# Setup of the transposed weights on the Scalar engine: order of the PSUM evacuation and its wait on the Vector engine

A Trainium2 kernel in raw Bass, reviewed for correctness before it was run.

## The reference

~~~python
import numpy as np
import jax
import jax.numpy as jnp
def _softmax(x, axis=-1):
    return jax.nn.softmax(x, axis=axis)
def _gelu(x):
    return jax.nn.gelu(x, approximate=True)
def _silu(x):
    return jax.nn.silu(x)
def _sigmoid(x):
    return jax.nn.sigmoid(x)
def _layernorm(x, axis=-1, eps=1e-05):
    m = jnp.mean(x, axis=axis, keepdims=True)
    v = jnp.var(x, axis=axis, keepdims=True)
    return (x - m) / jnp.sqrt(v + eps)
def _scatter_add(tgt, idx, src, axis=0):
    return tgt.at[idx].add(src)
def _segment_sum(src, seg, n):
    return jax.ops.segment_sum(src, seg, n)
kernel_name = 'mk_seq_preln_d1_jaxref_r8_008e20'
def setup_inputs(seed: int=0):
    np.random.seed(seed)
    _w = jnp.asarray
    def _L0_attn_setup():
        import jax, jax.numpy as jnp
        from jax import lax
        import numpy as np
        DIM = 128
        HIDDEN = 256
        DSTATE = 16
        DRANK = 64
        K = 4
        N, T = (2, 128)
        def _s6_forward(x, W_in, conv_w, conv_b, W_gate, W_delta, delta_bias, A_log, D, W_out):
            uo = x @ W_in.T
            u, o = (uo[..., :HIDDEN], uo[..., HIDDEN:])
            uc = lax.conv_general_dilated(u.transpose(0, 2, 1), conv_w, (1,), [(K - 1, 0)], feature_group_count=HIDDEN, dimension_numbers=('NCH', 'OIH', 'NCH'))
            u = jax.nn.silu((uc + conv_b[None, :, None]).transpose(0, 2, 1))
            g = u @ W_gate.T
            delta_lo = g[..., :DRANK]
            b = g[..., DRANK:DRANK + DSTATE]
            c = g[..., DRANK + DSTATE:]
            delta = jax.nn.softplus(delta_lo @ W_delta.T + delta_bias)
            A = -jnp.exp(A_log)
            def step(h, inp):
                d_t, u_t, b_t, c_t = inp
                forget = jnp.exp(A * d_t[..., None])
                h = forget * h + (d_t * u_t)[..., None] * b_t[:, None, :]
                y_t = jnp.einsum('nhs,ns->nh', h, c_t)
                return (h, y_t)
            h0 = jnp.zeros((x.shape[0], HIDDEN, DSTATE), x.dtype)
            xs = (delta.transpose(1, 0, 2), u.transpose(1, 0, 2), b.transpose(1, 0, 2), c.transpose(1, 0, 2))
            _, ys = lax.scan(step, h0, xs)
            y = ys.transpose(1, 0, 2) + D * u
            y = y * jax.nn.sigmoid(o) * o
            return y @ W_out.T
        key = jax.random.key(seed)
        ks = jax.random.split(key, 8)
        x = jax.random.normal(ks[0], (N, T, DIM), jnp.float32)
        s_in = DIM ** (-0.5)
        W_in = jax.random.uniform(ks[1], (2 * HIDDEN, DIM), jnp.float32, -s_in, s_in)
        s_h = HIDDEN ** (-0.5)
        W_gate = jax.random.uniform(ks[2], (DRANK + 2 * DSTATE, HIDDEN), jnp.float32, -s_h, s_h)
        s_d = DRANK ** (-0.5)
        W_delta = jax.random.uniform(ks[3], (HIDDEN, DRANK), jnp.float32, -s_d, s_d)
        W_out = jax.random.uniform(ks[4], (DIM, HIDDEN), jnp.float32, -s_h, s_h)
        s_k = K ** (-0.5)
        conv_w = jax.random.uniform(ks[5], (HIDDEN, 1, K), jnp.float32, -s_k, s_k)
        conv_b = jax.random.uniform(ks[6], (HIDDEN,), jnp.float32, -s_k, s_k)
        dt_max, dt_min = (np.log(0.1), np.log(0.001))
        dt = jnp.exp(jax.random.uniform(ks[7], (HIDDEN,), jnp.float32) * (dt_max - dt_min) + dt_min)
        dt = jnp.clip(dt, 0.0001)
        delta_bias = dt + jnp.log(-jnp.expm1(-dt))
        A_log = jnp.broadcast_to(jnp.log(jnp.arange(1, DSTATE + 1, dtype=jnp.float32)), (HIDDEN, DSTATE)).copy()
        D = jnp.ones((HIDDEN,), jnp.float32)
        return dict(x=x, W_in=W_in, conv_w=conv_w, conv_b=conv_b, W_gate=W_gate, W_delta=W_delta, delta_bias=delta_bias, A_log=A_log, D=D, W_out=W_out)
    _L0_attn_in = _L0_attn_setup()
    def _L0_ffn_setup():
        import jax, jax.numpy as jnp
        import numpy as np
        B, S, D = (1, 256, 128)
        E, K, F = (8, 2, 176)
        NS = 2
        SCALE = 2.5
        def _swiglu_mlp(x, wg, wu, wd):
            return jax.nn.silu(x @ wg) * (x @ wu) @ wd
        key = jax.random.key(seed)
        ks = jax.random.split(key, 8)
        s = 0.02
        return {'hidden_states': jax.random.normal(ks[0], (B, S, D), jnp.float32), 'gate_w': jax.random.normal(ks[1], (E, D), jnp.float32) * s, 'w_gate': jax.random.normal(ks[2], (E, D, F), jnp.float32) * s, 'w_up': jax.random.normal(ks[3], (E, D, F), jnp.float32) * s, 'w_down': jax.random.normal(ks[4], (E, F, D), jnp.float32) * s, 'sw_gate': jax.random.normal(ks[5], (D, F * NS), jnp.float32) * s, 'sw_up': jax.random.normal(ks[6], (D, F * NS), jnp.float32) * s, 'sw_down': jax.random.normal(ks[7], (F * NS, D), jnp.float32) * s}
    _L0_ffn_in = _L0_ffn_setup()
    _d = {'L0_attn_x': _L0_attn_in['x'], 'L0_attn_W_in': _L0_attn_in['W_in'], 'L0_attn_conv_w': _L0_attn_in['conv_w'], 'L0_attn_conv_b': _L0_attn_in['conv_b'], 'L0_attn_W_gate': _L0_attn_in['W_gate'], 'L0_attn_W_delta': _L0_attn_in['W_delta'], 'L0_attn_delta_bias': _L0_attn_in['delta_bias'], 'L0_attn_A_log': _L0_attn_in['A_log'], 'L0_attn_D': _L0_attn_in['D'], 'L0_attn_W_out': _L0_attn_in['W_out'], 'L0_ffn_gate_w': _L0_ffn_in['gate_w'], 'L0_ffn_w_gate': _L0_ffn_in['w_gate'], 'L0_ffn_w_up': _L0_ffn_in['w_up'], 'L0_ffn_w_down': _L0_ffn_in['w_down'], 'L0_ffn_sw_gate': _L0_ffn_in['sw_gate'], 'L0_ffn_sw_up': _L0_ffn_in['sw_up'], 'L0_ffn_sw_down': _L0_ffn_in['sw_down']}
    _x0 = _d['L0_attn_x']
    _d['L0_attn_x'] = jax.random.normal(jax.random.fold_in(jax.random.key(seed), 1), (32, 256, 128), dtype=_x0.dtype)
    del _x0
    return _d
def reference(L0_attn_x, L0_attn_W_in, L0_attn_conv_w, L0_attn_conv_b, L0_attn_W_gate, L0_attn_W_delta, L0_attn_delta_bias, L0_attn_A_log, L0_attn_D, L0_attn_W_out, L0_ffn_gate_w, L0_ffn_w_gate, L0_ffn_w_up, L0_ffn_w_down, L0_ffn_sw_gate, L0_ffn_sw_up, L0_ffn_sw_down):
    def _L0_attn_ref(x, W_in, conv_w, conv_b, W_gate, W_delta, delta_bias, A_log, D, W_out):
        import jax, jax.numpy as jnp
        from jax import lax
        import numpy as np
        DIM = 128
        HIDDEN = 256
        DSTATE = 16
        DRANK = 64
        K = 4
        N, T = (2, 128)
        def _s6_forward(x, W_in, conv_w, conv_b, W_gate, W_delta, delta_bias, A_log, D, W_out):
            uo = x @ W_in.T
            u, o = (uo[..., :HIDDEN], uo[..., HIDDEN:])
            uc = lax.conv_general_dilated(u.transpose(0, 2, 1), conv_w, (1,), [(K - 1, 0)], feature_group_count=HIDDEN, dimension_numbers=('NCH', 'OIH', 'NCH'))
            u = jax.nn.silu((uc + conv_b[None, :, None]).transpose(0, 2, 1))
            g = u @ W_gate.T
            delta_lo = g[..., :DRANK]
            b = g[..., DRANK:DRANK + DSTATE]
            c = g[..., DRANK + DSTATE:]
            delta = jax.nn.softplus(delta_lo @ W_delta.T + delta_bias)
            A = -jnp.exp(A_log)
            def step(h, inp):
                d_t, u_t, b_t, c_t = inp
                forget = jnp.exp(A * d_t[..., None])
                h = forget * h + (d_t * u_t)[..., None] * b_t[:, None, :]
                y_t = jnp.einsum('nhs,ns->nh', h, c_t)
                return (h, y_t)
            h0 = jnp.zeros((x.shape[0], HIDDEN, DSTATE), x.dtype)
            xs = (delta.transpose(1, 0, 2), u.transpose(1, 0, 2), b.transpose(1, 0, 2), c.transpose(1, 0, 2))
            _, ys = lax.scan(step, h0, xs)
            y = ys.transpose(1, 0, 2) + D * u
            y = y * jax.nn.sigmoid(o) * o
            return y @ W_out.T
        return _s6_forward(x, W_in, conv_w, conv_b, W_gate, W_delta, delta_bias, A_log, D, W_out)
    def _L0_ffn_ref(hidden_states, gate_w, w_gate, w_up, w_down, sw_gate, sw_up, sw_down):
        import jax, jax.numpy as jnp
        import numpy as np
        B, S, D = (1, 256, 128)
        E, K, F = (8, 2, 176)
        NS = 2
        SCALE = 2.5
        def _swiglu_mlp(x, wg, wu, wd):
            return jax.nn.silu(x @ wg) * (x @ wu) @ wd
        identity = hidden_states
        x = hidden_states.reshape(-1, hidden_states.shape[-1])
        T = x.shape[0]
        logits = x.astype(jnp.float32) @ gate_w.astype(jnp.float32).T
        scores = jax.nn.softmax(logits, axis=-1)
        topk_w, topk_i = jax.lax.top_k(scores, K)
        topk_w = topk_w / (topk_w.sum(-1, keepdims=True) + 1e-20) * SCALE
        combine = jnp.zeros((T, E), jnp.float32).at[jnp.arange(T)[:, None], topk_i].set(topk_w)
        g = jax.nn.silu(jnp.einsum('td,edf->etf', x, w_gate)) * jnp.einsum('td,edf->etf', x, w_up)
        expert_out = jnp.einsum('etf,efd->etd', g, w_down)
        y = jnp.einsum('te,etd->td', combine, expert_out).astype(x.dtype)
        y = y.reshape(identity.shape)
        return y + _swiglu_mlp(identity, sw_gate, sw_up, sw_down)
    x = L0_attn_x
    x = x + _L0_attn_ref(_layernorm(x, axis=-1), L0_attn_W_in, L0_attn_conv_w, L0_attn_conv_b, L0_attn_W_gate, L0_attn_W_delta, L0_attn_delta_bias, L0_attn_A_log, L0_attn_D, L0_attn_W_out)
    x = x + _L0_ffn_ref(_layernorm(x, axis=-1), L0_ffn_gate_w, L0_ffn_w_gate, L0_ffn_w_up, L0_ffn_w_down, L0_ffn_sw_gate, L0_ffn_sw_up, L0_ffn_sw_down)
    return x
_drawn_inputs = setup_inputs
def setup_inputs(seed=0):
    import zlib
    import numpy as np
    out = dict(_drawn_inputs(seed))
    spreads = {'L0_attn_D': (1.0, 0.6)}
    factors = {'L0_attn_W_gate': 8.0,
     'L0_attn_W_delta': 8.0,
     'L0_attn_delta_bias': 8.0,
     'L0_attn_A_log': 8.0,
     'L0_ffn_gate_w': 5.296,
     'L0_ffn_w_gate': 4.663,
     'L0_ffn_w_up': 4.622,
     'L0_ffn_w_down': 4.622,
     'L0_ffn_sw_gate': 5.855,
     'L0_ffn_sw_up': 5.833,
     'L0_ffn_sw_down': 5.844}
    for name, (base, spread) in spreads.items():
        noise = np.random.default_rng([zlib.crc32(name.encode()), seed]).standard_normal(out[name].shape)
        drawn = base * np.exp(spread * noise) if base else spread * noise
        out[name] = jnp.asarray(drawn.astype(out[name].dtype))
    for name, factor in factors.items():
        out[name] = (out[name] * factor).astype(out[name].dtype)
    return out
~~~

## The kernel before

This version failed with a data race:

~~~text
PsumBankConflict: PSUM bank conflict (core 0): Activation READ(work0_ps) and the earlier DVE READ(work0_ps) both use PSUM bank 4, partitions 0-31, and nothing orders them: the earlier instruction is DVE instruction #30 and engine Activation is only synchronized with DVE instructions through #22. Two engines may not access one 2048-byte PSUM bank within the same 32-partition quadrant at the same time, reads included and whether or not their bytes overlap (here partitions 0-127 on DVE and 0-127 on Activation): the bank is one single-ported RAM per partition and the hardware does not arbitrate. On trn2 the NEFF runs to completion and NRT reports TRAINIUM_NC_ERROR_TYPE_PSUM_COLLISION (NRT_EXEC_COMPLETED_WITH_ERR, code 1004), a colliding read can return corrupted data and a colliding Activation or DVE write is mostly dropped; measured for every pairing of a PE write, an Activation read or write and a DVE read or write in one block, clean across quadrants and across banks. Order the two with a semaphore wait, or put them on different banks. (neuron-cc's scheduler fences such pairs, in a pass concourse does not run; Tile serializes the accesses to each PSUM bank.)
Prior Instruction I-6243 : DVE TensorCopy out=[dt.float32r@router_part0_set:[[8, 128], [1, 8]]] in=[dt.float32@work0_ps_set:[[512, 128], [1, 8]]]  update:S[weights_ready]++1
[cut]
~~~

Parts that the change does not touch are left out, as marked.

~~~python
import math
from contextlib import ExitStack
import concourse.bass as bass
from concourse import mybir
ALU = mybir.AluOpType
ACT = mybir.ActivationFunctionType
AX = mybir.AxisListType
F32 = mybir.dt.float32
F32R = mybir.dt.float32r
P = 128
SEQS, T, DIM = 32, 256, 128
HIDDEN, STATES, RANK, TAPS = 256, 16, 64, 4
HALVES = HIDDEN // P
TILES = T // P
GS = 4
CB = P // GS
JB = P // CB
SG = STATES // GS
GROUPS = HALVES * SG
GATES = RANK + 2 * STATES
EXPERTS, WIDTH, SHARED = 8, 176, 352
ROUTED = EXPERTS * WIDTH
FEATURES = ROUTED + SHARED
RCHUNKS = ROUTED // P
CHUNKS = -(-FEATURES // P)
LAST = FEATURES - (CHUNKS - 1) * P
NSH = CHUNKS - RCHUNKS
PADDED = CHUNKS * P
PAIRS = CHUNKS // 2
COMBS = 1 + (RCHUNKS - 1) // 2
PARTS = 2
PRODUCTS = ((0, 0), (1, 0), (0, 1))
EPS = 1e-5
SCALE = 2.5
LOW = 32
FILL = 6
RX, RU, RI, RS, RR, RP = 5, 3, 4, 3, 3, 3
OWN = (0, 4)
OTHERS = GROUPS - len(OWN)
GATE_BANK = [0, 2, 1, 0, 0, 0, 0]
UP_BANK = [1, 0, 2, 1, 1, 2, 1]
EARLY = 4
COMB_BANK = [0, 1, 0, 1, 0, 1]
# ... lines 44 to 57 left out
def build(nc, x, W_in, conv_w, conv_b, W_gate, W_delta, delta_bias, A_log, Dskip, W_out,
          gate_w, w_gate, w_up, w_down, sw_gate, sw_up, sw_down, out):
    with ExitStack() as ctx:
        def sb(name, shape, dt=F32):
            return ctx.enter_context(nc.sbuf_tensor(name, shape, dt))
        def sem(name):
            return ctx.enter_context(nc.semaphore(name))
# ... lines 65 to 83 left out
        skip_d = sb("skip_d", [P, HALVES])
        neg_a = sb("neg_a", [P, HALVES * JB * SG])
        skip = sb("skip", [P, HALVES, P])
        eps = sb("eps", [P, 1])
# ... lines 88 to 134 left out
        decay_ps = ctx.enter_context(nc.psum_tensor("decay_ps", [P, 2, JB, T], F32))
        banks = [ctx.enter_context(nc.psum_tensor(f"work{i}_ps", [P, 512], F32)) for i in range(3)]
        acc_ps = ctx.enter_context(nc.psum_tensor("acc_ps", [P, 512], F32))
# ... lines 138 to 152 left out
        bc_dram = nc.dram_tensor("bc_rows", (GS, 2, SG, T), F32).ap()
# ... lines 154 to 161 left out
        prep = sem("prep")
        prep_a = sem("prep_a")
        turned = sem("turned")
        neg_ready = sem("neg_ready")
        conv_ready = sem("conv_ready")
        act_weights = sem("act_weights")
        weights_ready = sem("weights_ready")
        decay_zero = sem("decay_zero")
        x_loaded = [sem(f"x_loaded{i}") for i in range(RX)]
# ... lines 171 to 202 left out
        sum_done = sem("sum_done")
        y_taken = sem("y_taken")
        proj_mm = sem("proj_mm")
        x1_done = sem("x1_done")
        xn2T_mm = sem("xn2T_mm")
        xn2T_high = sem("xn2T_high")
        xn2T_rest = sem("xn2T_rest")
        xn2T_low = sem("xn2T_low")
        logit_mm = sem("logit_mm")
        top_done = sem("top_done")
        best_done = sem("best_done")
        marked_done = sem("marked_done")
        shifted_done = sem("shifted_done")
        expd_done = sem("expd_done")
        comb_steps = sem("comb_steps")
        comb_split = sem("comb_split")
        combT_mm = sem("combT_mm")
        combT_done = sem("combT_done")
        ffg_mm = sem("ffg_mm")
        ffu_mm = sem("ffu_mm")
        silu_done = sem("silu_done")
        h_done = sem("h_done")
        cb_mm = sem("cb_mm")
        hc_done = sem("hc_done")
        down_mm = sem("down_mm")
        result_done = sem("result_done")
        stored = [sem(f"stored{i}") for i in range(2)]
        x_t = x.rearrange("n (j p) d -> n p j d", p=P)
        out_t = out.rearrange("n (j p) d -> n p j d", p=P)
        conv_loads = [
            (win_rows, W_in.rearrange("(c p) d -> p c d", p=P)),
            (taps[:], conv_w.rearrange("(c p) o k -> p c (o k)", p=P)),
        ]
        setup_loads = [
            (wgate_rows, W_gate),
            (wdelta_rows, W_delta.rearrange("(c p) r -> p c r", p=P)),
            (wout_rows, W_out),
            (router_rows, gate_w),
            (vector_rows[0:HALVES, :], conv_b.rearrange("(c p) -> c p", p=P)),
            (wdelta[GATES:GATES + 1, :, :], delta_bias.rearrange("(o c p) -> o c p", o=1, p=P)),
            (vector_rows[HALVES:, :], Dskip.rearrange("(c p) -> c p", p=P)),
        ]
        for g in range(SG):
            setup_loads.append((a_log_rows[g * HALVES * JB:(g + 1) * HALVES * JB, :].rearrange("b (c s) -> b c s", s=GS),
                                A_log.rearrange("(b c) (g s) -> g b c s", c=CB, s=GS)[g]))
        ffn_loads = [
            (gate_staged[:, NSH * P:].rearrange("d (e f) -> d e f", e=EXPERTS), w_gate.rearrange("e d f -> d e f")),
            (gate_staged[:, 0:SHARED], sw_gate),
            (up_staged[:, NSH * P:].rearrange("d (e f) -> d e f", e=EXPERTS), w_up.rearrange("e d f -> d e f")),
            (up_staged[:, 0:SHARED], sw_up),
            (ffn_down[:, NSH:, :], w_down.rearrange("e f d -> (e f) d").rearrange("(c p) d -> p c d", p=P)),
            (ffn_down[:, 0:NSH - 1, :], sw_down[0:SHARED - LAST, :].rearrange("(c p) d -> p c d", p=P)),
            (ffn_down[0:LAST, NSH - 1, :], sw_down[SHARED - LAST:, :]),
        ]
        def count(value):
            return max(value, 0)
        def step(body, k):
            body(k, lambda lag: 0 <= k + lag < SEQS)
        def steps(body, first):
            for k in range(first, SEQS + 3):
                step(body, k)
        turned_ps = decay_ps[:].rearrange("p w (g h) t -> p (w g) (h t)", h=2)
        turned_vectors = banks[0][:, 16:16 + 2 * HALVES]
        turned_a = banks[0][:, 32:32 + HALVES * JB * SG]
        ACT_WEIGHTS = 4 * HALVES
        EARLY_WEIGHTS = 4
        WEIGHTS = EARLY_WEIGHTS + 1 + HALVES + 1 + HALVES + 1
        block = ctx.enter_context(nc.Block())
        @block.sync
        def _(sp):
            sp.dma_start(x_in[0][:], x_t[0]).then_inc(x_loaded[0], 16)
            for to, source in conv_loads:
                sp.dma_start(to, source).then_inc(conv_loaded, 16)
            for to, source in setup_loads:
                sp.dma_start(to, source).then_inc(w_loaded, 16)
            def body(k, on):
                if on(1):
                    n = k + 1
                    sp.wait_ge(bc_out, 16 * (n + 1))
                    sp.wait_ge(inject_done, count(GROUPS * k))
                    sp.wait_ge(read_done, count(OTHERS * k))
                    sp.wait_ge(read_own_done, count(len(OWN) * k))
                    for which, landed in enumerate((b_in, c_in)):
                        rows_of = bc_dram[:, which, :, :].rearrange("s g t -> s (g t)")
                        sp.dma_start(bc[n % 2][:, which, :, :].rearrange("p g t -> p (g t)"),
                                     rows_of.unsqueeze(0).broadcast_to([CB, GS, SG * T])).then_inc(landed, 16)
                if on(-3):
                    n = k - 3
                    sp.wait_ge(result_done, n + 1)
                    sp.dma_start(out_t[n], result[n % 2][:]).then_inc(stored[n % 2], 16)
                if on(4):
                    n = k + 4
                    sp.wait_ge(x1_done, count(n - RX + 1))
                    sp.dma_start(x_in[n % RX][:], x_t[n]).then_inc(x_loaded[n % RX], 16)
                if on(1):
                    n = k + 1
                    sp.wait_ge(dd_done, n + 1)
                    sp.wait_ge(du_done, n + 1)
                    if n == 0:
                        sp.wait_ge(weights_ready, WEIGHTS)
                    for half in range(HALVES):
                        sp.wait_ge(decay_done, count(SG * (HALVES * n + half - RP + 1)))
                        sp.wait_ge(inject_done, count(SG * (HALVES * n + half - RP + 1)))
                        for j in range(JB):
                            source = dd[j * CB:(j + 1) * CB, half, :, :].rearrange("c w t -> c (w t)")
                            sp.dma_start(rep[(HALVES * n + half) % RP][:, j, :, :].rearrange("p w t -> p (w t)"),
                                         source.unsqueeze(1).broadcast_to([CB, GS, 2 * T])).then_inc(rep_in[half], 16)
                if k == -1:
                    sp.wait_ge(turned, 2)
                    for to, source in ffn_loads:
                        sp.dma_start(to, source).then_inc(ffn_loaded, 16)
                if on(2):
                    n = k + 2
                    sp.wait_ge(g_done, n + 1)
                    sp.wait_ge(b_in, 16 * n)
                    sp.wait_ge(c_in, 16 * n)
                    sp.dma_start(bc_dram.rearrange("s w g t -> (w g) s t"), g_sb[RANK:GATES, :]).then_inc(bc_out, 16)
            steps(body, -3)
            for b in range(2):
                sp.wait_ge(stored[b], 16 * (SEQS // 2))
        @block.gpsimd
        def _(pool):
            pool.memset(ident[:], 0.0).then_inc(ident_steps, 1)
            pool.memset(sum_sel[:], 1.0).then_inc(ident_steps, 1)
            pool.memset(csel_rows, 0.0).then_inc(ident_steps, 1)
            pool.wait_ge(ident_steps, 3)
            pool.affine_select(out=ident[:], in_=ident[:], compare_op=ALU.not_equal, fill=1.0, base=0,
                               pattern=[[-1, P]], channel_multiplier=1).then_inc(consts, 1)
            pool.affine_select(out=sum_sel[:], in_=sum_sel[:], compare_op=ALU.is_ge, fill=0.0, base=0,
                               pattern=[[-GS, CB]], channel_multiplier=1).then_inc(ident_steps, 1)
            pool.wait_ge(ident_steps, 4)
            pool.affine_select(out=sum_sel[:], in_=sum_sel[:], compare_op=ALU.is_ge, fill=0.0, base=GS - 1,
                               pattern=[[GS, CB]], channel_multiplier=-1).then_inc(consts, 1)
            pool.wait_ge(consts, 2)
            def body(k, on):
                def inject_group(n, q):
                    half, g = divmod(q, SG)
                    at = GROUPS * n + q
                    if g == 0:
                        pool.wait_ge(rep_in[half], 16 * JB * (n + 1))
                        if half == 0:
                            pool.wait_ge(b_in, 16 * (n + 1))
                    pool.wait_ge(state_done, count(at - RI + 1))
                    du_all = rep[(HALVES * n + half) % RP][:, :, 1, :]
                    b_all = bc[n % 2][:, 0, g, :].unsqueeze(1).broadcast_to([P, JB, T])
                    pool.tensor_tensor(inject[:, at % RI], du_all, b_all, ALU.mult).then_inc(inject_done, 1)
                def read_group(n, q):
                    half, g = divmod(q, SG)
                    at = others(n, q)
                    pool.wait_ge(state_done, GROUPS * n + q + 1)
                    if q == 0:
                        pool.wait_ge(c_in, 16 * (n + 1))
                    pool.wait_ge(sum_done, count(of_others(at - RR) + 1))
                    c_all = bc[n % 2][:, 1, g, :].unsqueeze(1).broadcast_to([P, JB, T])
                    pool.tensor_tensor(read[:, at % RR], state[:, at % RS], c_all, ALU.mult).then_inc(read_done, 1)
                def injects(*qs):
                    if on(0):
                        for q in qs:
                            inject_group(k, q)
                def reads(*qs):
                    if on(0):
                        for q in qs:
                            read_group(k, q)
                injects(1)
                injects(2)
                injects(3)
                reads(1)
                injects(4)
                reads(2)
                reads(3)
                injects(5)
                injects(6)
                injects(7)
                if on(3) or on(-1):
                    pool.wait_ge(ln_rstd, k + 4)
                    pool.tensor_tensor(shift[:], neg_mean[:], rstd[:], ALU.mult).then_inc(ln_shift, 1)
                if on(1):
                    inject_group(k + 1, 0)
                reads(5)
                reads(6)
                reads(7)
            step(body, -3)
            for part, first in enumerate((0, LOW)):
                expert_rows = csel_rows[first:first + EXPERTS, :]
                pool.memset(expert_rows, 1.0).then_inc(ident_steps, 1)
                pool.wait_ge(ident_steps, 5 + 2 * part)
                pool.affine_select(out=expert_rows, in_=expert_rows, compare_op=ALU.is_ge, fill=0.0, base=0,
                                   pattern=[[1, ROUTED]], channel_multiplier=-WIDTH).then_inc(ident_steps, 1)
                pool.wait_ge(ident_steps, 6 + 2 * part)
                pool.affine_select(out=expert_rows, in_=expert_rows, compare_op=ALU.is_ge, fill=0.0, base=WIDTH - 1,
                                   pattern=[[-1, ROUTED]], channel_multiplier=WIDTH).then_inc(consts, 1)
                pool.wait_ge(consts, 3 + part)
            pool.wait_ge(turned, 2)
            for staged in (gate_staged, up_staged):
                pool.memset(staged[:, SHARED:NSH * P], 0.0).then_inc(padded, 1)
            steps(body, -2)
        @block.scalar
        def _(act):
            def copy_weights():
                act.wait_ge(turned, 2)
                act.activation(neg_a[:], turned_a, ACT.Exp).then_inc(prep_a, 1)
                for half in range(HALVES):
                    cols = slice(half * P, (half + 1) * P)
                    act.copy(wg[:, half, :], turned_ps[:, 3, half * P:half * P + GATES]).then_inc(act_weights, 1)
                    act.copy(wdelta[0:RANK, half, :],
                             turned_ps[0:RANK, 3, (2 + half) * P:(3 + half) * P]).then_inc(act_weights, 1)
                    act.copy(wo[0][:, half, :], turned_ps[:, 2, cols]).then_inc(act_weights, 1)
                    act.copy(wout[:, half, :], turned_ps[:, 2, (2 + half) * P:(3 + half) * P]).then_inc(act_weights, 1)
            def body(k, on):
                f = k - 2
                def silu(p):
                    at = PAIRS * f + p
                    act.wait_ge(ffg_mm, at + 1)
                    act.wait_ge(h_done, count(at - 1))
                    act.activation(g_silu[p % 2][:], banks[GATE_BANK[p]][:], ACT.Silu).then_inc(silu_done, 1)
                def decays(n, q):
                    half, g = divmod(q, SG)
                    at = GROUPS * n + q
                    if g == 0:
                        act.wait_ge(rep_in[half], 16 * JB * (n + 1))
                    if (q - 2) % GROUPS in OWN:
                        act.wait_ge(decay_zero, owned_before(at - 1) + 1)
                    else:
                        act.wait_ge(state_done, count(at - 1))
                    for j in range(JB):
                        col = (g * HALVES + half) * JB + j
                        last = act.activation(decay_ps[:, at % 2, j, 1:T], rep[(HALVES * n + half) % RP][:, j, 0, 1:T], ACT.Exp,
                                              scale=neg_a[:, col:col + 1])
                    last.then_inc(decay_done, 1)
                if on(1) or on(-2):
                    act.preload_act_table_set("silu_and_others")
                if on(-2):
                    silu(0)
                    silu(1)
                if on(2):
                    n = k + 2
                    act.wait_ge(ln_shift, k + 3)
                    act.wait_ge(xnT_mm, n)
                    for j in range(TILES):
                        last = act.activation(xn[:, j, :], x_in[n % RX][:, j, :], ACT.Identity, scale=rstd[:, j:j + 1],
                                              bias=shift[:, j:j + 1])
                    last.then_inc(ln1_done, 1)
                if on(-2):
                    silu(2)
                    silu(3)
                if on(1):
                    n = k + 1
                    act.wait_ge(gate_mm, n + 1)
                    act.wait_ge(y_taken, count(HALVES * (n - 1)))
                    act.activation(gate[n % 2][:].rearrange("p c t -> p (c t)"), gate_ps[:],
                                   ACT.Silu).then_inc(gate_done, 1)
                if k >= -1 and (on(2) or on(0) or on(-2)):
                    act.preload_act_table_set("natural_log_exp_and_others")
                if on(-2):
                    act.wait_ge(shifted_done, f + 1)
                    act.activation(expd[:], shifted[:, :, FILL:], ACT.Exp).then_inc(expd_done, 1)
                    act.wait_ge(comb_steps, 4 * f)
                    act.activation(scores[:, :, 1, :], shifted[:, :, FILL:], ACT.Exp, bias=small[:, 0:1]).then_inc(expd_done, 1)
                if on(0):
                    decays(k, 2)
                if on(2):
                    n = k + 2
                    act.wait_ge(xnT_mm, n + 1)
                    act.wait_ge(gate_mm, n)
                    act.copy(xnT_parts[0][:, TAPS - 1:], xnT_ps).then_inc(xnT_high, 1)
                if on(0):
                    decays(k, 3)
                if k == 1:
                    act.wait_ge(ffn_loaded, 16 * len(ffn_loads))
                    act.wait_ge(padded, 2)
                    act.copy(ffn_gate[0][:], gate_staged).then_inc(ffn_high, 1)
                    act.copy(ffn_up[0][:], up_staged).then_inc(ffn_high, 1)
                if on(-2):
                    act.wait_ge(combT_mm, f + 1)
                    act.wait_ge(cb_mm, COMBS * f)
                    act.copy(combT[:], combT_ps).then_inc(combT_done, 1)
                if on(2):
                    n = k + 2
                    act.wait_ge(xnT_rest, n + 1)
                    act.copy(xnT_parts[1][:, TAPS - 1:], xnT_ps).then_inc(xnT_low, 1)
                if k == -2:
                    copy_weights()
                if k == -1:
                    act.wait_ge(weights_ready, WEIGHTS)
                    decays(0, 0)
                    decays(0, 1)
                if on(0):
                    decays(k, 4)
                if on(1) and k >= 0:
                    act.preload_act_table_set("softplus")
                    n = k + 1
                    act.wait_ge(z_copied, n + 1)
                    act.wait_ge(du_done, n)
                    if on(-2):
                        act.wait_ge(combT_done, f + 1)
                    act.activation(delta_ps, z_sb[:], ACT.Softplus).then_inc(delta_done, 1)
                if on(2) or on(-2):
                    act.preload_act_table_set("silu_and_others")
                if on(-2):
                    silu(EARLY)
                if on(1) and k >= 0:
                    n = k + 1
                    act.wait_ge(du_done, n + 1)
                    for half in range(HALVES):
                        act.wait_ge(rep_in[half], 16 * JB * n)
                    act.copy(dd[:, :, 0, :], delta_ps).then_inc(dd_done, 1)
                if on(2):
                    n = k + 2
                    act.wait_ge(conv_mm, n + 1)
                    if k == -2:
                        act.wait_ge(weights_ready, EARLY_WEIGHTS)
                    act.wait_ge(sum_done, count(GROUPS * (n - RU) + SG + 1))
                    for half in range(HALVES):
                        last = act.activation(u[n % RU][:, half, :], conv_ps[:, half * T:(half + 1) * T], ACT.Silu,
                                              bias=conv_bias[:, half:half + 1])
                    last.then_inc(u_done, 1)
                if on(-2):
                    silu(5)
                if on(2):
                    n = k + 2
                    act.wait_ge(g_mm, n + 1)
                    act.wait_ge(bc_out, 16 * n)
                    act.wait_ge(z_mm, n)
                    act.copy(g_sb[0:GATES, :], g_ps).then_inc(g_done, 1)
                if k == -2:
                    act.preload_act_table_set("softplus")
                    act.wait_ge(z_mm, 1)
                    act.activation(delta_ps, z_ps, ACT.Softplus).then_inc(delta_done, 1)
                    act.copy(z_sb[:], z_ps).then_inc(z_copied, 1)
                    act.wait_ge(du_done, 1)
                    act.copy(dd[:, :, 0, :], delta_ps).then_inc(dd_done, 1)
                if on(-2):
                    silu(6)
                if on(3) or on(2) or on(-1):
                    act.preload_act_table_set("natural_log_exp_and_others")
                if on(0):
                    decays(k, 5)
                if on(3) or on(-1):
                    act.wait_ge(ln_shift, k + 3)
                    if on(3):
                        act.wait_ge(ln1_var, TILES * (k + 4))
                    if on(-1):
                        act.wait_ge(ln2_var, TILES * k)
                    act.activation(log_var[:], mean_var[:, :, 1], ACT.Ln, bias=eps[:, 0:1]).then_inc(ln_small, 1)
                    act.activation(neg_mean[:], mean_var[:, :, 0], ACT.Copy, scale=-1.0).then_inc(ln_small, 1)
                    act.wait_ge(ln_small, 2 * (k + 4))
                    act.activation(rstd[:], log_var[:], ACT.Exp, scale=-0.5).then_inc(ln_rstd, 1)
                if on(0):
                    decays(k, 6)
                if on(-1):
                    n = k - 1
                    act.wait_ge(ln_shift, k + 4)
                    act.wait_ge(xn2T_mm, n)
                    for j in range(TILES):
                        last = act.activation(xn2[:, j, :], x1[n % 2][:, j, :], ACT.Identity,
                                              scale=rstd[:, TILES + j:TILES + j + 1],
                                              bias=shift[:, TILES + j:TILES + j + 1])
                    last.then_inc(ln2_done, 1)
                if on(2) and k >= -1:
                    n = k + 2
                    act.wait_ge(delta_done, n)
                    act.wait_ge(z_mm, n + 1)
                    act.copy(z_sb[:], z_ps).then_inc(z_copied, 1)
                if on(0):
                    decays(k, 7)
                if on(-1):
                    n = k - 1
                    act.wait_ge(xn2T_mm, n + 1)
                    act.wait_ge(ffu_mm, count(PAIRS * (n - 1)))
                    act.copy(xn2T_parts[n % 2][0][:], xn2T_ps).then_inc(xn2T_high, 1)
                    act.wait_ge(xn2T_rest, n + 1)
                    act.copy(xn2T_parts[n % 2][1][:], xn2T_ps).then_inc(xn2T_low, 1)
                if on(1) and k >= 0:
                    decays(k + 1, 0)
                    decays(k + 1, 1)
            step(body, -3)
            steps(body, -2)
        @block.vector
        def _(dve):
            for part in xnT_parts:
                dve.memset(part[:, 0:TAPS - 1].bitcast(F32), 0.0).then_inc(prep, 1)
            dve.memset(comb_parts[:].bitcast(F32), 0.0).then_inc(prep, 1)
            dve.memset(mean_var[:], 1.0).then_inc(prep, 1)
            dve.memset(eps[:], EPS).then_inc(prep, 1)
            dve.memset(shifted[:], 2.0).then_inc(prep, 1)
            dve.memset(small[:], math.log(1e-20)).then_inc(prep, 1)
            dve.memset(wdelta[RANK:GATES, :, :], 0.0).then_inc(prep, 1)
            dve.memset(g_sb[GATES:GATES + 1, :], 1.0).then_inc(prep, 1)
            def body(k, on):
                f = k - 2
                def scan(q):
                    at = GROUPS * k + q
                    dve.wait_ge(decay_done, at + 1)
                    dve.wait_ge(inject_done, at + 1)
                    decays = decay_ps[:, at % 2].rearrange("p j t -> p (j t)")
                    if q in OWN:
                        to = decays
                    else:
                        dve.wait_ge(read_done, count(others(k, q) - RS + 1))
                        to = state[:, others(k, q) % RS].rearrange("p j t -> p (j t)")
                    dve.tensor_tensor_scan(to, decays,
                                           inject[:, at % RI].rearrange("p j t -> p (j t)"), 0.0,
                                           ALU.mult, ALU.add).then_inc(state_done, 1)
                def read_own_group(q):
                    at = own(k, q)
                    dve.wait_ge(state_done, GROUPS * k + q + 1)
                    dve.wait_ge(c_in, 16 * (k + 1))
                    if at >= 1:
                        dve.wait_ge(sum_done, GROUPS * ((at - 1) // len(OWN)) + OWN[(at - 1) % len(OWN)] + 1)
# ... lines 612 to 783 left out
            dve.wait_ge(turned, 2)
            dve.tensor_copy(conv_bias[:], turned_vectors[:, 0:HALVES]).then_inc(weights_ready, 1)
            dve.tensor_copy(skip_d[:], turned_vectors[:, HALVES:]).then_inc(weights_ready, 1)
            dve.tensor_copy(router[:], banks[0][:, 0:EXPERTS]).then_inc(weights_ready, 1)
            dve.tensor_copy(router_parts[0][:], banks[0][:, 0:EXPERTS]).then_inc(weights_ready, 1)
            dve.wait_ge(weights_ready, EARLY_WEIGHTS)
            dve.tensor_tensor(router_parts[1][:], router[:], router_parts[0][:].bitcast(F32),
                              ALU.subtract).then_inc(weights_ready, 1)
            for half in range(HALVES):
                dve.tensor_scalar(skip[:, half, :], ident[:], skip_d[:, half:half + 1], None,
                                  ALU.mult).then_inc(weights_ready, 1)
            dve.wait_ge(prep_a, 1)
            dve.tensor_scalar(neg_a[:], neg_a[:], -1.0, None, ALU.mult).then_inc(weights_ready, 1)
            dve.wait_ge(act_weights, ACT_WEIGHTS)
            for half in range(HALVES):
                dve.tensor_tensor(wo[1][:, half, :], turned_ps[:, 2, half * P:(half + 1) * P],
                                  wo[0][:, half, :].bitcast(F32), ALU.subtract).then_inc(weights_ready, 1)
            dve.memset(decay_ps[:, :, :, 0:1], 0.0).then_inc(decay_zero, 1)
            dve.wait_ge(consts, 4)
            dve.tensor_copy(csel[:], csel_rows).then_inc(weights_ready, 1)
            steps(body, -2)
        @block.tensor
        def _(pe):
# ... lines 807 to 813 left out
            def turn_rest():
# ... lines 815 to 817 left out
                arows = HALVES * JB * SG
                pe.transpose(turned_a, a_log_rows, ident[0:arows, 0:arows])
                for half in range(HALVES):
                    cols = slice(half * P, (half + 1) * P)
# ... lines 822 to 827 left out
            def body(k, on):
# ... lines 829 to 895 left out
                if on(1):
# ... lines 897 to 899 left out
                    else:
                        if k == -1:
                            pe.wait_ge(weights_ready, WEIGHTS)
                        pe.wait_ge(z_copied, n + 1)
                    for half in range(HALVES):
# ... lines 905 to 1101 left out
_INS = ['L0_attn_x', 'L0_attn_W_in', 'L0_attn_conv_w', 'L0_attn_conv_b', 'L0_attn_W_gate', 'L0_attn_W_delta',
        'L0_attn_delta_bias', 'L0_attn_A_log', 'L0_attn_D', 'L0_attn_W_out', 'L0_ffn_gate_w', 'L0_ffn_w_gate',
        'L0_ffn_w_up', 'L0_ffn_w_down', 'L0_ffn_sw_gate', 'L0_ffn_sw_up', 'L0_ffn_sw_down']
def kernel(**inputs):
# ... lines 1106 to 1111 left out
    for name in _INS:
        a = _np.ascontiguousarray(inputs[name])
        arrays[f"in_{name}_dram"] = a
        args.append(nc.dram_tensor(f"in_{name}_dram", a.shape, _mybir.dt.from_np(a.dtype), kind="ExternalInput").ap())
    args.append(nc.dram_tensor("out_0_dram", (SEQS, T, DIM), _mybir.dt.float32, kind="ExternalOutput").ap())
# ... lines 1117 to 1120 left out
~~~

## The change

The small transposed parameters (convolution bias, skip vector, router and the state-decay matrix) share one PSUM work bank, and both the Vector and the Scalar engine evacuate it. The change makes the Scalar engine copy its own weights from the other banks first. It then waits until the Vector engine has finished its four copies out of the shared bank, and only then takes the exponential of the decay matrix. The two engines' reads of that bank are thereby ordered, and the wait is mostly hidden behind the weight copies.

~~~diff
--- before.py
+++ after.py
@@ -399,16 +399,17 @@
         @block.scalar
         def _(act):
             def copy_weights():
                 act.wait_ge(turned, 2)
-                act.activation(neg_a[:], turned_a, ACT.Exp).then_inc(prep_a, 1)
                 for half in range(HALVES):
                     cols = slice(half * P, (half + 1) * P)
                     act.copy(wg[:, half, :], turned_ps[:, 3, half * P:half * P + GATES]).then_inc(act_weights, 1)
                     act.copy(wdelta[0:RANK, half, :],
                              turned_ps[0:RANK, 3, (2 + half) * P:(3 + half) * P]).then_inc(act_weights, 1)
                     act.copy(wo[0][:, half, :], turned_ps[:, 2, cols]).then_inc(act_weights, 1)
                     act.copy(wout[:, half, :], turned_ps[:, 2, (2 + half) * P:(3 + half) * P]).then_inc(act_weights, 1)
+                act.wait_ge(weights_ready, EARLY_WEIGHTS)
+                act.activation(neg_a[:], turned_a, ACT.Exp).then_inc(prep_a, 1)
             def body(k, on):
                 f = k - 2
                 def silu(p):
                     at = PAIRS * f + p
~~~

## The check

The check is the build for the chip, then a run in the instruction-level simulator with its race detector on. The run must end, and the outputs must be finite and agree with the reference within bounds. The ways it can end:

A. it passes
B. a data race: two accesses to the same memory (SBUF, PSUM or DRAM) that nothing orders, a PSUM bank conflict among them
C. a semaphore race: a wait that different increments can meet, or an increment or clear that is not ordered with a wait and can change what the wait sees
D. deadlock or hang: instructions wait on each other for ever, whether the build finds the cycle, the simulator stops, or the run times out
E. NaN or inf turns up in an output or on the way
F. wrong values: finite, but they differ from the reference by more than the check allows
G. a read of memory that was never written or still holds another tile's data, or an access out of bounds
H. the build refuses the kernel: no space, an operand or instruction that the hardware rules do not allow, or a check of the builder such as low-precision accumulation
I. the chip stops the program with an error

## The review, before the run

**Bank 4 (`work0_ps`), the bank of the reported conflict.** `decay_ps` is 2·4·256 fp32 = 8 KiB per partition, so it fills banks 0–3 and `banks[0]` is bank 4. PE writes it in the setup transposes, and both readers first wait `turned` ≥ 2.

- DVE reads it four times: `conv_bias`, `skip_d`, `router` and `router_parts[0]`. Each read increments `weights_ready`.
- ACT reads it once in setup, through `turned_a` (columns 32–63).
- In the new order ACT waits `act.wait_ge(weights_ready, EARLY_WEIGHTS)` with `EARLY_WEIGHTS = 4`. In the code shown, DVE is the only engine that increments `weights_ready`, and the fourth increment is the `router_parts[0]` copy, the instruction named in the error. All four DVE reads therefore finish before the Exp.
- In the other direction, DVE's next setup instructions (`router_parts[1]`, `skip`) read SBUF only. DVE then stops at `dve.wait_ge(prep_a, 1)`, which the Exp increments, so later DVE use of bank 4 comes after the Exp.

**Counts.** `weights_ready` gets 4 + 1 + 2 + 1 + 2 + 1 = 11 = `WEIGHTS`, unchanged. `act_weights` gets 4 per half, 8 = `ACT_WEIGHTS`, unchanged. `prep_a` gets one increment. All waits are `wait_ge`, and the new wait sits on a monotone semaphore incremented in one engine's program order.

**Deadlock.** The new edge is ACT waiting for DVE's first four copies. Those depend only on `turned` and earlier DVE work, not on `prep_a` or `act_weights`. DVE waits for `prep_a` and then for `act_weights` ≥ 8. ACT reaches both without needing more than four `weights_ready`. There is no cycle.

**Banks 2 and 3.** ACT copies `turned_ps[:, 3, …]` and `turned_ps[:, 2, …]`. DVE reads bank 2 for `wo[1]` only after `act_weights` ≥ 8. The `decay_ps` memset over banks 0–3 follows that wait in DVE order. The first decays on ACT wait for `WEIGHTS`, which includes the `csel` copy after the memset.

**What the old order gave for free.** Exp used to come before every `act_weights` increment, so `act_weights` ≥ 8 also implied that ACT had read bank 4. It no longer does. A PE instruction that waits only on `act_weights` and then writes bank 4 would now race.

- The g and z matmuls of sequence 0 consume u and g results. `u_done` and `g_done` come later on ACT than `copy_weights`, so these are covered.
- xnT of sequence 1 needs `ln1_done` from ACT's next step, also later.
- The gate projection at k = −1 waits for `WEIGHTS`, which contains the `neg_a` scaling after `prep_a`.
- That leaves the convolution of sequence 0, which can start after `xnT_low`, before the Exp. Its bank is not shown. `GATE_BANK`/`UP_BANK` keep bank index 2 free at pair 4, around ACT's read of `conv_ps`, which suggests `conv_ps` is `banks[2]`. If it were `banks[0]`, PE would already have needed explicit waits for the four DVE reads.

This is the place that deserves the least trust.

**Activation table.** The step at k = −3 ends with `natural_log_exp_and_others`. The next preload at k = −2 (`silu_and_others`) comes after `copy_weights`. Copy and Identity do not change the set, so Exp still finds its table in the new position.

**`neg_a` data.** Written by ACT, negated in place by DVE after `prep_a`, and read by `decays` after `WEIGHTS`. A_log is scaled by 8, so the largest magnitude is about 16^8 ≈ 4e9, which is finite, and the decays underflow cleanly to zero. The shape [128, 32] matches `turned_a`.

**Staging reuse.** SP's `ffn_loads` and Pool's padding wait on `turned` ≥ 2. PE's transposes are then done, and the moved Exp reads PSUM, not the staging rows.

**Remaining risk.** The earlier run stopped in setup, so this evidence does not exercise the steady state. The visible steady-state waits are unchanged and consistent: `state_done` against decay buffer reuse, and `decay_zero` for the owned groups.

Chances: A 0.75, B 0.13, C 0.01, D 0.03, E 0.01, F 0.04, G 0.01, H 0.01, I 0.01.

Forecast: A.

## The result

The version failed with a data race.

~~~text
RaceCondition: Single-core race (core 0)
WRITE(decay_ps) without proper synchronization with prior op READ(decay_ps) which is DVE instruction #35, but this WRITE is only synchronized with DVE instructions through #30.
Prior Instruction I-6252 : DVE TensorTensor wait:S[act_weights]>=8 out=[dt.float32r@wo1_set:[[256, 128], [1, 128]]] in=[dt.float32@decay_ps_set+1024:[[2048, 128], [1, 128]], dt.float32@wo0_set:[[256, 128], [1, 128]]] op=AluOpType.subtract  update:S[weights_ready]++1
Current Instruction I-6254 : DVE Memset out=[dt.float32@decay_ps_set:[[2048, 128], [256, 8]]] mode=Const constant=0  update:S[decay_zero]++1
~~~

## The repair

A later version passed the same check. Against the failing version:

~~~diff
--- before.py
+++ after.py
@@ -793,18 +793,19 @@
             for half in range(HALVES):
                 dve.tensor_scalar(skip[:, half, :], ident[:], skip_d[:, half:half + 1], None,
                                   ALU.mult).then_inc(weights_ready, 1)
             dve.wait_ge(prep_a, 1)
             dve.tensor_scalar(neg_a[:], neg_a[:], -1.0, None, ALU.mult).then_inc(weights_ready, 1)
             dve.wait_ge(act_weights, ACT_WEIGHTS)
             for half in range(HALVES):
                 dve.tensor_tensor(wo[1][:, half, :], turned_ps[:, 2, half * P:(half + 1) * P],
                                   wo[0][:, half, :].bitcast(F32), ALU.subtract).then_inc(weights_ready, 1)
+            dve.wait_ge(weights_ready, WEIGHTS - 1)
             dve.memset(decay_ps[:, :, :, 0:1], 0.0).then_inc(decay_zero, 1)
             dve.wait_ge(consts, 4)
             dve.tensor_copy(csel[:], csel_rows).then_inc(weights_ready, 1)
             steps(body, -2)
         @block.tensor
         def _(pe):
             def turn_conv():
                 pe.wait_ge(consts, 1)
                 pe.wait_ge(prep, PARTS + 7 + HALVES * TAPS)
~~~

## Why

**The fault lies in the tail of the Vector engine's setup, which the change did not touch.** The lines are:

- `dve.tensor_tensor(wo[1][:, half, :], turned_ps[:, 2, half * P:(half + 1) * P], …)`
- directly after that loop, `dve.memset(decay_ps[:, :, :, 0:1], 0.0).then_inc(decay_zero, 1)`

`turned_ps` is a view of `decay_ps`. Between the last subtract and the memset there is no wait.

**The bytes.** `decay_ps` has 2·4·256 = 2048 fp32 per partition. `turned_ps[:, 2, :]` starts at element 1024. With `half` = 0 the subtract reads elements 1024–1151, which is the message's `decay_ps_set+1024`, 128 wide. With `half` = 1 it reads 1152–1279. The memset writes `[256, 8]`, that is elements 0, 256, 512, 768, 1024, 1280, 1536 and 1792. Element 1024 meets the `half` = 0 read. The `half` = 1 read is missed by one element, since 1280 is just past its end.

**The numbers in the message.** The first report names the `router_parts[0]` copy as DVE #30. Counting on in code order:

- `router_parts[1]` is #31.
- The two `skip` products are #32 and #33.
- The `neg_a` negation is #34.
- The `half` = 0 subtract is #35, as reported, and `half` = 1 is #36.
- The memset is #37.

The last wait on the Vector engine's own progress is `dve.wait_ge(weights_ready, EARLY_WEIGHTS)`, with value 4, which covers #30. The later wait on `prep_a` brings nothing newer, because the highest `weights_ready` count that ACT has waited for before its Exp is 4. The wait on `act_weights` proves that ACT's copies are done and says nothing about #31 to #36. Hence "only synchronized with DVE instructions through #30". The checker does not take program order on the Vector engine as completion, so the memset is an unordered write after read.

**What the change did.** It moved the Exp behind the four reads of bank 4, and that works. The memset follows `dve.wait_ge(prep_a, 1)`, which the Exp increments, so the Exp had already run, and the report is now a different one. By reading, the memset fault was already in the earlier version. That version's run stopped at the bank conflict, so the fault there is not run.

**The repair.** One line, `dve.wait_ge(weights_ready, WEIGHTS - 1)`, stands before the memset. `WEIGHTS` is 4 + 1 + 2 + 1 + 2 + 1 = 11, so the wait is for 10. The increments before it in Vector order are 4 + 1 + 2 + 1 + 2 = 10, the last two being the subtracts. The eleventh is the `csel` copy, which comes after the memset. Ten can therefore be met only when both reads of `decay_ps` are complete, and the wait cannot block on its own successor. This is a real ordering, and the later version passed with it. The Exp's new place and its wait stay in the passing version. They cure the earlier conflict and have nothing to do with this one.

**Not settled.** The evidence does not show whether the hardware would ever let the memset overtake the read. The memset's wait alone, with the Exp in its earlier place, was not run; by reading it would leave the bank conflict, since it stands after the four reads of bank 4 and orders nothing for ACT before its Exp.

## On a chip

Nothing shown proves harm on a chip: the Trainium skill's "VectorE: DVE Perf Modes" reports measured stale data only for a same-engine read after write, and this is a write after read. By the code, the one shared element is the first element of the `half` = 0 read, and a whole further subtract stands before the memset, so an actual overtaking looks unlikely. If it happened, column 0 of `wo[1][:, 0, :]` would be computed from zero, with no error shown to report it.

## The review in hindsight

The step that fell short is under "Banks 2 and 3": "The `decay_ps` memset over banks 0–3 follows that wait in DVE order." The review used the wait on `act_weights` ≥ 8 to order ACT's reads against the memset, which is right. It then let "DVE order" stand in place of a look at the Vector engine's own reads by `wo[1]`, in effect taking program order on one engine as completion.

The code shown argues against that. `dve.wait_ge(weights_ready, EARLY_WEIGHTS)` stands before a subtract whose inputs the same engine has just written. Pool waits on its own `ident_steps`, and ACT on its own `ln_small`. Asking the same question of the memset finds two reads of `turned_ps[:, 2, …]`, an alias of `decay_ps`, with no such wait after them. Working out the offsets gives the shared element 1024.

The review also noted that the earlier run stopped in setup, but drew from it only that the steady state was untested. The Vector setup behind `dve.wait_ge(prep_a, 1)`, which waits for the Exp that the run stopped at, was equally unproven.

Its least trusted place, the convolution's bank, was not reported by either run, and the repair shown does not touch it. Its account of the moved Exp was right: the four-count wait orders bank 4, and the run got past it.

## What to carry to other kernels

When a run stops at a first race, everything after that point is untested, so a fix that removes the report must be followed by a fresh reading of the later code, unchanged lines included. For each write to a buffer, look for earlier accesses by the same engine (PE matmuls of one row tile after one another apart) as well as by others, through every alias of the buffer, and name the semaphore wait or explicit drain that proves they are complete. A wait on another engine's semaphore covers the issuing engine's own instructions only as far as that other engine had itself waited for them, directly or through further engines, before that increment.
